# A change to a kernel

A Trainium2 kernel in raw Bass. Each change is traced through the code before it is run; then its result is given, and at the end why.

## The inputs

The reference program's inputs, by name, type and shape:

~~~text
x: float32 [6250, 128]
src: int32 [106250]
dst: int32 [106250]
edge_attr_3: float32 [106250, 3]
edge_attr_64: float32 [106250, 64]
edge_weight: float32 [106250]
L0_gnn_virt_h: float32 [1, 128]
L0_gnn_virt_edge_index: int32 [2, 1]
L0_gnn_Wq: float32 [128, 128]
L0_gnn_bq: float32 [128]
L0_gnn_Wk: float32 [128, 128]
L0_gnn_bk: float32 [128]
L0_gnn_Wv: float32 [128, 128]
L0_gnn_bv: float32 [128]
L1_gnn_W1n: float32 [128, 128]
L1_gnn_b1n: float32 [128]
L1_gnn_W2n: float32 [128, 128]
L1_gnn_b2n: float32 [128]
L1_gnn_W1e: float32 [64, 128]
L1_gnn_b1e: float32 [128]
L1_gnn_W2e: float32 [128, 128]
L1_gnn_b2e: float32 [128]
L1_gnn_gin_eps: float32 []
L1_gnn_rms_w: float32 [128]
L2_gnn_W_up0: float32 [32, 32]
L2_gnn_W_up1: float32 [32, 32]
L2_gnn_mlp_w0: float32 [8, 64]
L2_gnn_mlp_b0: float32 [64]
L2_gnn_mlp_w1: float32 [64, 64]
L2_gnn_mlp_b1: float32 [64]
L2_gnn_mlp_w2: float32 [64, 128]
L2_gnn_mlp_b2: float32 [128]
L2_gnn_W_out0: float32 [64, 32]
L2_gnn_W_out1: float32 [64, 32]
L3_gnn_W_src: float32 [128, 128]
L3_gnn_b_src: float32 [128]
L3_gnn_W_dst: float32 [128, 128]
L3_gnn_b_dst: float32 [128]
L3_gnn_W_v: float32 [128, 128]
L3_gnn_b_v: float32 [128]
~~~

## The kernel

This version passes the check below. Parts that the changes do not touch are left out, as marked.

~~~python
import itertools
from contextlib import ExitStack
import concourse.bass as bass
from concourse import mybir
P = 128
N_NODES = 6250
N_EDGES = 106250
D = 128
BLOCK = 4
STREAMS = 4
X_TILES = 12
N_TILES = -(-N_NODES // P)
GROUP = 4
N_GROUPS = -(-N_EDGES // (P * GROUP))
N_CHUNKS = GROUP * N_GROUPS
USED = -(-N_EDGES // P)
# ... lines 17 to 19 left out
CHUNKS_PAD = CHUNK_TILES * P
ROWS = (N_TILES + 1) * P
N_BLOCKS = -(-N_TILES // BLOCK)
LONG_ROUND = 16
LEAD0, LEAD2 = 7, 6
FULL_TILES = N_NODES // P
REST = N_NODES - FULL_TILES * P
HEADS0, HDIM0 = 8, 16
ED = 64
MUL, NB, RH = 32, 8, 64
SQ3 = 3.0 ** 0.5
AVG = 16.0
# ... lines 32 to 34 left out
LN_EPS = 1e-5
RMS_EPS = 1.1920929e-07
# ... lines 37 to 48 left out
A_NODE = "destinations are numbers of nodes"
# ... lines 50 to 53 left out
    def __init__(self, sem, by=1, base=0):
        self.sem, self.by, self.base, self.at, self.per, self.round = sem, by, base, 0, 0, 0
    def did(self, instruction):
        instruction.then_inc(self.sem, self.by)
        self.at += self.by
        return self, self.at
def wait(engine, *marks):
    last = {}
    for counter, at in marks:
        last[counter] = max(at, last.get(counter, 0))
    for counter, at in last.items():
        engine.wait_ge(counter.sem, counter.round * counter.per + (counter.base + at))
class Phase(ExitStack):
# ... lines 67 to 69 left out
    def sb(self, name, shape, dt=F32):
        return self.enter_context(self.nc.sbuf_tensor(f"{self.tag}_{name}", shape, dt))
    def sem(self, name):
        self.sems.append(self.nc.alloc_semaphore(f"{self.tag}_{name}"))
# ... lines 74 to 79 left out
class Group:
    def __init__(self, i, u, per_round=ROUND):
        self.i, self.u, self.n, self.per_round = i, u, i * per_round + u, per_round
        self.r2 = u % 2
        self.old = lambda k: not isinstance(self.n, int) or self.n >= k
    def at(self, k):
        return self.u % k
    def turn(self, k):
        return self.i * (self.per_round // k) + self.u // k
    def upto(self, k):
        return self.i * self.per_round + (self.u + k + 1)
def pipeline(nc, stages, per_round=ROUND, rounds=(2, N_GROUPS // ROUND)):
    depth = max(lag for lag, _ in stages)
    assert depth <= per_round
    def step(i, v):
        for lag, fn in stages:
            g = Group(i, v - lag, per_round)
            if isinstance(g.n, int) and not 0 <= g.n < N_GROUPS:
                continue
# ... lines 99 to 106 left out
def build(nc, a):
    PE, V, A, G, SP = nc.tensor, nc.vector, nc.scalar, nc.gpsimd, nc.sync
    ENGINES = (PE, V, A, G, SP)
    earlier, cleared = [], Counter(nc.alloc_semaphore("cleared"))
    root = ExitStack()
# ... lines 112 to 118 left out
    q_t = dram("q_t", [ROWS, D])
# ... lines 120 to 124 left out
    def by_tile(table):
        return table.rearrange("(t p) d -> p t d", p=P)
    def carry(engine, sem):
        engine.sem_inc(sem, 1)
    def sb(ctx, name, shape, dt=F32):
        return ctx.enter_context(nc.sbuf_tensor(name, shape, dt))
    x = sb(root, "x", [P, N_TILES, D])
    acc = sb(root, "acc", [P, 2, ROWS])
    xt = sb(root, "xt", [P, N_TILES, D])
    local = sb(root, "local", [P, N_CHUNKS])
    src_c = sb(root, "src_c", [P, CHUNKS_PAD], I32)
    base_of = sb(root, "base_of", [1, N_CHUNKS], I32)
    inv_root_deg = sb(root, "inv_root_deg", [P, N_TILES])
    w_sdv, b_sdv = (sb(root, n, [P, 3 * D]) for n in ("w_sdv", "b_sdv"))
    of_nodes = sb(root, "of_nodes", [P, 7, D])
    w2e, w1n, w2n, w_up, b2e, b2n, rms_w = (of_nodes[:, n, :] for n in range(7))
    w_out = sb(root, "w_out", [P, 2, D])
# ... lines 142 to 148 stand in the diff
    bank = [banks[:, i, :] for i in range(8)]
    def summed_tiles(half, tiles):
        return acc[:, half, tiles.start * P:tiles.stop * P].rearrange("p (t d) -> p t d", d=P)
    def summed_tile(half, tile):
        return acc[:, half, tile * P:(tile + 1) * P]
    def vec_row(v):
        return v.rearrange("(a n) -> a n", a=1).to_broadcast([P, v.shape[0]])
    def vec_col(v):
        return v.rearrange("(n a) -> n a", a=1)
# ... lines 158 to 164 stand in the diff
        d_ints, d_base, d_out = (dma(n) for n in ("d_ints", "d_base", "d_out"))
        ints = sb(ctx, "ints", [P, CHUNK_TILES, 2 * P + 2], I32)
# ... lines 167 to 184 stand in the diff
        iota_i, node_i = sb(ctx, "iota_i", [P, P], I32), sb(ctx, "node_i", [P, 1], I32)
# ... lines 186 to 192 stand in the diff
                        base=0, pattern=[[-1, P]], channel_multiplier=1).then_inc(made_ident, 1)
        cleared = [g.did(G.memset(to[:], 0.0)) for to in (w_up, w_out)]
        cleared.append(g.did(G.memset(acc[:], 0.0)))
        wait(V, m1, m2)
        v.did(V.tensor_copy(node_iota[:], iota_i[:]))
        v.did(V.tensor_scalar(minus_node[:], node_i[:], -1.0, None, ALU.mult))
# ... lines 199 to 206 left out
        m = v.did(V.tensor_scalar(first[:], ints[:, :, 1:2], N_NODES, None, ALU.min))
# ... lines 208 to 211 left out
        m_step = v.did(V.tensor_tensor(step[:], ints[:, :, 0:P], ints[:, :, 1:P + 1], ALU.subtract))
        turned = [(sources, src_c, CHUNKS_PAD, m_sources), (apart, local, N_CHUNKS, m_apart)]
        copied = []
        for n, (lo, (of, to, end, ready)) in enumerate(itertools.product((0, GROUP), turned)):
# ... lines 216 to 223 stand in the diff
            m = pe.did(m)
            end = min(end, hi * P)
            yield V, 0.7
            wait(V, m)
            copied.append(v.did(V.tensor_copy(to[:, lo * P:end], to_bank[:, 0:end - lo * P])))
# ... lines 229 to 236 left out
        for table in (q_t, fdst_t):
            d_out.did(SP.dma_start(table[N_TILES * P:ROWS, :], zeros[:]))
        yield A, 1.0
        wait(A, m_step)
        m = act.did(A.activation(reset[:], step[:], ACT.Copy, scale=STEP))
# ... lines 242 to 245 left out
        closing += [(d_out, d_out.at), base_in, *copied, *cleared]
    def sliced(t, k):
        return t[:, 0:k.size]
    class Stream:
        def __init__(self, ctx, number, n_streams):
            self.ctx, self.number = ctx, number
            self.pe, self.v, self.act, self.g = (Counter(ctx.sem(f"{n}{number}")) for n in ("pe", "v", "act", "g"))
            self.out = Counter(ctx.sem(f"out{number}"), 16)
            self.small = self.sb("small", [P, 5, BLOCK])
            self.stats = self.sb("stats", [P, BLOCK, 6])
            self.mean_var = self.sb("mean_var", [P, BLOCK, 2])
            self.n_banks = 2 if n_streams <= STREAMS else 1
            self.bank = [bank[self.n_banks * number + n % self.n_banks] for n in range(2)]
        def sb(self, name, shape, dt=F32):
            return self.ctx.sb(f"{name}{self.number}", shape, dt)
        def start(self, block):
            self.first = block * BLOCK
            self.size = min(BLOCK, N_TILES - self.first)
            self.own = slice(self.first, self.first + self.size)
            self.last_block = [(c, c.at) for c in (self.pe, self.v, self.act, self.g) if c.at]
            self.last_out = [(self.out, self.out.at)] if self.out.at else []
            self.entered = []
        def enter(self, engine):
            if engine not in self.entered:
                self.entered.append(engine)
                wait(engine, *self.last_block)
        def rows_are_out(self, engine):
            wait(engine, *self.last_out)
# ... lines 274 to 277 left out
        def transpose(self, of, to, n, ready=()):
            yield PE, 0.14 * self.size
            self.enter(PE)
            wait(PE, *ready)
            for j in range(self.size):
                m = PE.transpose(self.bank[n][:, j * P:(j + 1) * P], of(j), ident[:])
# ... lines 284 to 287 left out
            return self.act.did(A.activation(sliced(to, self), self.wide(n), ACT.Copy))
        def project(self, pairs, n, ready):
            yield PE, 0.25 * self.size * len(pairs)
            wait(PE, *ready)
            for j in range(self.size):
                for k, (xt, w) in enumerate(pairs):
                    m = PE.matmul(self.bank[n][:, j * P:(j + 1) * P], xt[:, j, :], w,
                                  start=(k == 0), stop=(k == len(pairs) - 1))
# ... lines 296 to 308 stand in the diff
        def layernorm(self, z, to, ready):
            yield V, 0.35 * self.size
            wait(V, *ready)
            for j in range(self.size):
                m = self.v.did(V.bn_stats(self.stats[:, j, :], z[:, j, :]))
# ... lines 314 to 320 stand in the diff
                                                  op1=ALU.mult))
            yield A, 0.4 * self.size
            self.rows_are_out(A)
            wait(A, m)
            for j in range(self.size):
                m = self.act.did(A.activation(to(j), z[:, j, :], ACT.Identity, scale=self.small[:, 0, j:j + 1],
                                              bias=self.small[:, 4, j:j + 1]))
            return m
        def project2(self, xt, ready, w, bias, to):
            done = []
            for j in range(0, self.size, 2):
# ... lines 332 to 334 left out
                wait(PE, *(ready if j < 2 * self.n_banks else done[-1:]))
# ... lines 336 to 339 left out
                if j == 0:
                    self.enter(V)
                    self.rows_are_out(V)
                wait(V, m)
# ... lines 344 to 350 stand in the diff
                    k.start(b)
                    yield from steps()
            def age(s):
                return chained[s].first if chained[s] else -1
            streams = [Stream(ctx, s, n_streams) for s in range(n_streams)]
            chained = [None] * bool(also) + streams
# ... lines 357 to 363 stand in the diff
                engine, weight = upcoming[s]
                engine_free[engine] = at + weight
                chain_free[s] = at + weight + HAND_OVER
                upcoming[s] = next(chains[s], None)
            if late:
                for e in (PE, V):
                    wait(e, *[(c, c.at) for k in streams for c in (k.pe, k.v, k.act)])
                late(ctx)
            for k in streams:
                for e in ENGINES:
                    wait(e, *[(c, c.at) for c in (k.pe, k.v, k.act, k.g, k.out) if c.at])
            for e in ENGINES:
                wait(e, *closing)
            ctx.end()
    def spread(col, width=D):
        return col.unsqueeze(2).to_broadcast([P, col.shape[1], width])
    def tiles_of(row, n):
        return row.unsqueeze(1).to_broadcast([P, n, row.shape[1]])
    def project_own(ctx, w, bias, table):
        pe, v, out = Counter(ctx.sem("pe_own")), Counter(ctx.sem("v_own")), Counter(ctx.sem("out_own"), 16)
        done = []
        for b in range(N_BLOCKS):
            own = slice(b * BLOCK, min((b + 1) * BLOCK, N_TILES))
            n = own.stop - own.start
            to = bank[b % 6][:, 0:n * P]
            if b >= 6:
                wait(PE, done[b - 6])
            for j in range(n):
                m = PE.matmul(to[:, j * P:(j + 1) * P], xt[:, own.start + j, :], w, start=True, stop=True)
            m = pe.did(m)
            wait(V, m)
            done.append(v.did(V.tensor_tensor(xt[:, own, :], to.rearrange("p (t d) -> p t d", t=n), tiles_of(bias, n), ALU.add)))
            wait(SP, done[-1])
            out.did(SP.dma_start(by_tile(table)[:, own, :], xt[:, own, :]))
        for e in (PE, V):
            wait(e, done[-1])
# ... lines 400 to 426 stand in the diff
            make = counters(ctx)
            pe, v, act = make("pe_z"), make("v_z"), make("act_z")
            turned = bank[7][:, 0:N_TILES * (HEADS0 + 1)].rearrange("p (t h) -> p t h", h=HEADS0 + 1)
            zs, zi = (ctx.sb(n, [P, N_TILES, HEADS0]) for n in ("zs", "zi"))
            deg, root_of = (ctx.sb(n, [P, N_TILES]) for n in ("deg", "root_of"))
# ... lines 432 to 437 left out
            mz = v.did(V.tensor_scalar(zs[:], turned[:, :, 0:HEADS0], 1e-6, None, ALU.add))
# ... lines 439 to 443 left out
            m = act.did(A.activation(root_of[:], deg[:], ACT.Sqrt))
            yield V, 0.4
            wait(V, m)
            m = v.did(V.reciprocal(inv_root_deg[:], root_of[:]))
            normed.append(m)
            closing.append(m)
        def make(k):
            z, t1 = k.sb("z", [P, BLOCK, D]), k.sb("t1", [P, BLOCK, D + 1])
            def by_head(t):
                return t.rearrange("p t (h c) -> p t h c", h=HEADS0)
            def steps():
# ... lines 455 to 462 left out
                m = k.v.did(V.tensor_tensor(by_head(sliced(z, k)), by_head(k.wide(0)),
                                            per_node[0][:, k.own, :].unsqueeze(3).to_broadcast([P, k.size, HEADS0, HDIM0]),
                                            ALU.mult))
# ... lines 466 to 468 left out
                m = k.g.did(G.tensor_tensor(sliced(z, k), sliced(z, k), x[:, k.own, :], ALU.add))
                m = yield from k.layernorm(z, lambda j: x[:, k.first + j, :], [m])
# ... lines 471 to 473 left out
                m = k.g.did(G.tensor_tensor(t1[:, 0:k.size, 1:], x[:, k.own, :], tiles_of(b2e[:], k.size), ALU.add))
# ... lines 475 to 480 left out
                for j in range(k.size):
                    m = k.act.did(A.activation(t1[:, j, 1:], t1[:, j, 1:], ACT.Copy,
                                               scale=inv_root_deg[:, k.first + j:k.first + j + 1]))
# ... lines 484 to 487 left out
        node_phase("after0", make, 7, sums_by_node)
    def after1():
        def make(k):
            h, ht, z, xb, sq = (k.sb(n, [P, BLOCK, D]) for n in ("h", "ht", "z", "xb", "sq"))
            t2 = k.sb("t2", [P, BLOCK, D])
            def steps():
                yield G, 1.4
                k.enter(G)
                mxb = k.g.did(G.tensor_tensor(sliced(xb, k), x[:, k.own, :], tiles_of(b2n[:], k.size), ALU.add))
                yield G, 1.4
                mxe = k.g.did(G.tensor_scalar(sliced(sq, k), x[:, k.own, :], eps1[:], None, ALU.mult))
                yield PE, 0.5 * k.size
                k.enter(PE)
                for j in range(k.size):
                    to = k.bank[0][:, j * P:(j + 1) * P]
                    PE.matmul(to, summed_tile(0, k.first + j), ident[:], start=True, stop=False)
                    m = PE.matmul(to, summed_tile(1, k.first + j), w2e[:], start=False, stop=True)
# ... lines 505 to 508 left out
                for j in range(k.size):
                    m = k.v.did(V.scalar_tensor_tensor(out=z[:, j, :], in0=k.wide(0)[:, j, :],
                                                       scalar=inv_root_deg[:, k.first + j:k.first + j + 1],
                                                       in1=sq[:, j, :], op0=ALU.mult, op1=ALU.add))
                ready = yield from k.transpose(lambda j: z[:, j, :], ht, 0, [m])
                yield PE, 1.0
                wait(PE, ready)
# ... lines 516 to 519 left out
                m = k.act.did(A.activation(sliced(h, k).rearrange("p t d -> p (t d)"), k.flat(1), ACT.Relu,
                                           bias=b1n[:]))
                m = yield from k.project([(h, w2n[:])], 0, [m])
                yield V, 0.7
                wait(V, m, mxb)
                m = k.v.did(V.tensor_tensor(sliced(z, k), k.wide(0), sliced(xb, k), ALU.add))
                yield G, 1.4
                wait(G, m)
                mg = k.g.did(G.tensor_tensor(sliced(xb, k), sliced(z, k), tiles_of(rms_w[:], k.size), ALU.mult))
                yield A, 0.7
                wait(A, m)
                m = k.act.did(A.activation(sliced(sq, k), sliced(z, k), ACT.Square))
# ... lines 532 to 538 stand in the diff
                    m = k.v.did(V.scalar_tensor_tensor(out=z[:, j, :], in0=xb[:, j, :], scalar=k.small[:, 0, j:j + 1],
                                                       in1=x[:, k.first + j, :], op0=ALU.mult, op1=ALU.add))
                m = yield from k.layernorm(z, lambda j: x[:, k.first + j, :], [m])
                ready = yield from k.transpose(lambda j: x[:, k.first + j, :], ht, 1, [m])
                m = yield from k.project([(ht, w_up[:])], 0, [ready])
# ... lines 544 to 551 left out
        node_phase("after1", make, 6)
    def after2():
        def make(k):
            z = k.sb("z", [P, BLOCK, D])
            t3 = k.sb("t3", [P, BLOCK, 2 * D])
            w_sv, b_sv = w_sdv[:, 0:2 * D], b_sdv[:, 0:2 * D]
            def steps():
                yield PE, 0.5 * k.size
                k.enter(PE)
                for j in range(k.size):
                    to = k.bank[0][:, j * P:(j + 1) * P]
                    PE.matmul(to, summed_tile(0, k.first + j), w_out[:, 0, :], start=True, stop=False)
                    m = PE.matmul(to, summed_tile(1, k.first + j), w_out[:, 1, :], start=False, stop=True)
# ... lines 565 to 572 left out
                m = k.v.did(V.tensor_tensor(sliced(z, k), k.wide(0), x[:, k.own, :], ALU.add))
                m = yield from k.layernorm(z, lambda j: x[:, k.first + j, :], [m])
                ready = yield from k.transpose(lambda j: x[:, k.first + j, :], xt[:, k.own, :], 1, [m])
                done = yield from k.project2(lambda j: xt[:, k.first + j, :], [ready], w_sv, b_sv, t3)
# ... lines 577 to 580 left out
        node_phase("after2", make, 6, late=lambda ctx: own_made.append(
            project_own(ctx, w_sdv[:, 2 * D:], b_sdv[:, 2 * D:], fdst_t)))
    def after3():
        inverted, minus, DIRECT = [], [], 3
        def inverses(ctx, closing):
            make = counters(ctx)
            v, act = make("v_i"), make("act_i")
            tiny = ctx.sb("tiny", [P, 1])
            m_tiny = v.did(V.memset(tiny[:], 1e-5))
            minus.append(ctx.sb("minus", [P, P]))
            minus.append(v.did(V.tensor_scalar(minus[0][:], ident[:], -1.0, None, ALU.mult)))
            blocks = [slice(b * BLOCK, min((b + 1) * BLOCK, N_TILES)) for b in range(DIRECT, N_BLOCKS)]
            yield A, 0.65 * len(blocks)
            wait(A, m_tiny)
            ready = [act.did(A.activation(xt[:, own, :], summed_tiles(0, own), ACT.Ln, bias=tiny[:])) for own in blocks]
            yield A, 0.65 * len(blocks)
            for own, m in zip(blocks, ready):
                wait(A, m)
                inverted.append(act.did(A.activation(xt[:, own, :], xt[:, own, :], ACT.Exp, scale=-1.0)))
            closing.append(minus[1])
        def make(k):
            z, y = (k.sb(n, [P, BLOCK, D]) for n in ("z", "y"))
            def steps():
                if k.first < DIRECT * BLOCK:
                    yield V, 3.9
                    k.enter(V)
                    m = k.v.did(V.tensor_scalar(sliced(z, k), summed_tiles(0, k.own), -1.0, -1e-30, ALU.mult, ALU.add))
                    wait(V, m)
                    m = k.v.did(V.reciprocal(sliced(z, k), sliced(z, k)))
                else:
                    yield V, 1.5
                    k.enter(V)
                    n = k.first // BLOCK - DIRECT
                    wait(V, inverted[n])
                    m = k.v.did(V.scalar_tensor_tensor(out=sliced(z, k), in0=summed_tiles(0, k.own), scalar=1e-30,
                                                       in1=xt[:, k.own, :], op0=ALU.add, op1=ALU.mult))
                    wait(V, m)
                    m = k.v.did(V.scalar_tensor_tensor(out=sliced(z, k), in0=sliced(z, k), scalar=2.0, in1=xt[:, k.own, :],
                                                       op0=ALU.subtract, op1=ALU.mult))
# ... lines 620 to 622 left out
                m = k.g.did(G.tensor_tensor(sliced(z, k), sliced(z, k), summed_tiles(1, k.own), ALU.mult))
# ... lines 624 to 626 left out
                for j in range(k.size):
                    to = k.bank[0][:, j * P:(j + 1) * P]
                    PE.matmul(to, z[:, j, :], minus[0][:], start=True, stop=False)
                    m = PE.matmul(to, ident[:], x[:, k.first + j, :], start=False, stop=True)
                m = k.pe.did(m)
                m = yield from k.layernorm(k.wide(0), lambda j: y[:, j, :], [m])
                yield SP, 0.4
                wait(SP, m)
                whole = min(k.size, FULL_TILES - k.first)
                if whole:
                    k.out.did(SP.dma_start(a["out"][k.first * P:(k.first + whole) * P, :]
                                           .rearrange("(t p) d -> p t d", p=P), y[:, 0:whole, :]))
                if whole < k.size:
# ... lines 640 to 645 stand in the diff
            self.ctx, self.sb, self.sem, self.table = ctx, ctx.sb, ctx.sem, table
            self.slots, self.sels, self.width, self.per_round = slots, sels, width, per_round
            self.half = per_round // 2
            self.rounds = (2 * ROUND // per_round, N_GROUPS // per_round)
            self.index_loads = self.rounds[1] - self.rounds[0] + 1
            self.from_ring = self.rounds[0] * per_round - self.half
            self.index = self.sb("index", [P, per_round * GROUP], I32)
            self.s_index = [self.sem(f"index{h}") for h in range(2)]
            self.rows = self.sb("rows", [P, slots, GROUP, width + own]) if rows is None else rows
            self.sel = self.sb("sel", [P, sels, GROUP, P]) if sel is None else sel
            self.s_rows = [self.sem(f"rows{u}") for u in range(slots)]
# ... lines 657 to 662 left out
            for to, of in fixed:
                SP.dma_start(to, of).then_inc(self.s_load, 16)
# ... lines 665 to 671 left out
        def indices(self, g):
            if g.u % self.half or not g.old(self.from_ring - self.half):
                return
            if isinstance(g.n, int) and g.n + self.half >= N_GROUPS:
# ... lines 676 to 680 left out
            SP.dma_start(self.index[:, other * half:(other + 1) * half],
                         src_c[:, ds((g.n + self.half) * GROUP, half)]).then_inc(self.s_index[other], 16)
        def gather(self, g, s_free, s_ahead=None, lead=0):
            self.indices(g)
            u = g.at(self.slots)
            h = g.u // self.half % 2
            from_ring = g.old(self.from_ring)
            if g.u % self.half == 0 and from_ring:
                G.wait_ge(self.s_index[h], (g.turn(self.per_round) - self.rounds[0] + 1 + h) * 16)
            if g.old(self.slots):
                G.wait_ge(s_free, g.upto(-self.slots))
            if s_ahead is not None and g.old(lead):
                G.wait_ge(s_ahead, g.upto(-lead))
# ... lines 694 to 701 stand in the diff
            return self.rows[:, g.at(self.slots)]
# ... lines 703 to 709 stand in the diff
            if g.old(self.sels):
                self.summed(V, g, -self.sels)
            V.tensor_tensor(self.place_of_sel(g),
                            iota.unsqueeze(1).to_broadcast([P, GROUP, P]),
                            local[:, ds(g.n * GROUP, GROUP)].unsqueeze(2).to_broadcast([P, GROUP, P]),
                            ALU.is_equal).then_inc(self.s_sel, 1)
        def selector(self, in_place=False):
            away = None if in_place else self.sb("away", [P, GROUP, P])
            s_away = self.sem("away")
            def distance(g):
# ... lines 720 to 724 left out
                to = self.place_of_sel(g) if in_place else away
                for i in range(GROUP):
                    m = A.activation(to[:, i, :], node_iota[:], ACT.Abs,
                                     bias=local[:, ds(g.n * GROUP + i, 1)], scale=-1.0)
                m.then_inc(s_away, 1)
            def at_zero(g):
# ... lines 731 to 733 left out
                A.activation(self.place_of_sel(g), self.place_of_sel(g) if in_place else away[:], ACT.Relu, bias=ones_col[:], scale=-1.0
# ... lines 735 to 738 left out
        def scatter(self, g, parts):
            for i in range(GROUP):
                n_bank, col = self.place(g, i)
                if i % 2 == 0 and g.old(2):
                    PE.wait_ge(self.s_added[i + 1], g.upto(-2))
                for k, rows in enumerate(parts(i)):
                    m = PE.matmul(bank[n_bank][0:rows.shape[1], col + k * P:col + (k + 1) * P], rows,
# ... lines 746 to 748 left out
        def add(self, i, s_scaled=None):
            def stage(g):
                if i == 0:
                    self.bases_to = self.bases(g, DVE_ENGINE)
                n_bank, col = self.place(g, i)
# ... lines 754 to 763 left out
                to = acc[:, :, ds(self.bases_to[i], P)]
                V.tensor_tensor(to, to, bank[n_bank][:, col:col + W].rearrange("p (k d) -> p k d", k=2), ALU.add
                                ).then_inc(self.s_added[i], 1)
            return stage
        def bases(self, g, engine):
            _, bases = nc.values_load_multi_w_load_instructions(
                base_of[0:1, ds(g.n * GROUP, GROUP)], engines=(engine,), min_val=0, max_val=N_NODES - 1,
                skip_runtime_bounds_check_because=A_NODE)
            return bases
        def run(self, stages, stored=()):
# ... lines 774 to 776 left out
            for e in ENGINES:
# ... lines 778 to 784 left out
    def quad(b, width=P):
        return bank[b][:, 0:GROUP * width].rearrange("p (i d) -> p i d", i=GROUP)
    def edges0():
        with Phase(nc, "e0", earlier) as ctx:
# ... lines 789 to 813 left out
            def load_queries(g):
                bases = ps.bases(g, SP_ENGINE)
                if not g.old(1):
                    wait(SP, *own_made[0])
                if g.old(QS):
                    SP.wait_ge(s_q, g.upto(-QS))
                for i in range(GROUP):
                    SP.dma_start(q_rows[:, g.at(QS), i, :], q_t[ds(bases[i], P), :]).then_inc(s_q_rows[g.at(QS)], 16)
            def turn(g):
                A.wait_ge(s_near[g.at(SPAN)], (g.turn(SPAN) + 1) * 16)
                if g.old(1):
                    A.wait_ge(s_t, g.upto(-1))
                A.activation(apart[:], near[:, g.at(SPAN)], ACT.Abs, bias=minus_node[:]).then_inc(s_apart, 1)
                A.wait_ge(s_apart, g.upto(0))
                if g.old(2):
                    A.wait_ge(s_q, g.upto(-2))
                    A.wait_ge(s_kept[g.r2], g.turn(2) * 16)
                A.activation(sel_t[:, g.r2], apart[:], ACT.Relu, bias=ones_col[:], scale=-1.0).then_inc(s_t, 1)
# ... lines 832 to 835 left out
            def queries_to_edges(g):
                PE.wait_ge(s_t, g.upto(0))
                PE.wait_ge(s_q_rows[g.at(QS)], (g.turn(QS) + 1) * 64)
# ... lines 839 to 844 left out
            def products(g):
# ... lines 846 to 849 left out
                V.tensor_tensor(prod[:], ps.row(g)[:, :, 0:D], quad(B_Q[g.r2]), ALU.mult
                                ).then_inc(s_prod, 1)
            def dot(g):
# ... lines 853 to 855 left out
                V.tensor_reduce(dots[:], prod[:].rearrange("p i (h c) -> p (i h) c", c=HDIM0), AX.X, ALU.add
                                ).then_inc(s_dots, 1)
            def score(g):
# ... lines 859 to 865 left out
                of = clip[:, g.r2, :].rearrange("p (i h) -> p i h", i=GROUP)
                A.activation(msg[:, g.at(SPAN), :, D:D + HEADS0], of, ACT.Exp, scale=0.25)
                if g.old(2):
                    A.wait_ge(s_msg, g.upto(-2))
                A.activation(scores(g), of, ACT.Exp, scale=0.25).then_inc(s_score, 1)
            def scores(g):
                return bank[B_S[g.r2]][:, 0:GROUP * HEADS0].rearrange("p (i h) -> p i h", i=GROUP)
            def message(g):
                V.wait_ge(s_score, g.upto(0))
                V.tensor_tensor(msg[:, g.at(SPAN), :, 0:D].rearrange("p i (h c) -> p i h c", c=HDIM0),
                                ps.row(g)[:, :, D:2 * D].rearrange("p i (h c) -> p i h c", c=HDIM0),
                                scores(g).unsqueeze(3).to_broadcast([P, GROUP, HEADS0, HDIM0]),
                                ALU.mult).then_inc(s_msg, 1)
# ... lines 879 to 883 left out
            later = [(w_sdv[:, n * D:(n + 1) * D], a[f"W_{name}_t"]) for n, name in enumerate(("src", "v", "dst"))]
            later += [(b_sdv[:, n * D:(n + 1) * D], vec_row(a[f"L3_gnn_b_{name}"])) for n, name in enumerate(("src", "v", "dst"))]
            loads = [(w2e[:], a["L1_gnn_W2e"]), (w1n[:], a["L1_gnn_W1n"]), (w2n[:], a["L1_gnn_W2n"]),
                      (b2e[:], vec_row(a["L1_gnn_b2e"])), (b2n[:], vec_row(a["L1_gnn_b2n"])),
                      (rms_w[:], vec_row(a["L1_gnn_rms_w"])), (b1n[:], vec_col(a["L1_gnn_b1n"])),
                      (eps1[:], a["gin_eps"].to_broadcast([P, 1])), (w_up[0:MUL, 0:MUL], a["L2_gnn_W_up0"])]
            loads += [(w_up[MUL + c:P:3, MUL + MUL * c:2 * MUL + MUL * c], a["L2_gnn_W_up1"]) for c in range(3)]
            loads += [(raw[rows, half, :], a[f"L2_gnn_W_{of}"]) for rows, half, of in (
# ... lines 892 to 896 left out
            def load_weights(g):
                if isinstance(g.n, int):
                    for n, (to, of) in enumerate(loads[2 * g.n:2 * g.n + 2], 2 * g.n):
                        if n == first_later:
                            wait(SP, *own_made[0])
                        SP.dma_start(to, of).then_inc(s_w, 16)
            def make_weights(g):
                if not isinstance(g.n, int) or g.n != ROUND + 2:
                    return
                V.wait_ge(s_w, 16 * len(loads))
                V.tensor_scalar(w_up[:], w_up[:], MUL ** -0.5, None, ALU.mult).then_inc(s_made, 1)
                V.tensor_scalar(eps1[:], eps1[:], 1.0, None, ALU.add).then_inc(s_made, 1)
                scale = (2 * MUL) ** -0.5 / AVG
                V.tensor_scalar(w_out[0:2 * MUL, 0, 0:MUL], raw[0:2 * MUL, 0, :], scale, None, ALU.mult).then_inc(s_made, 1)
                for c, (lo, half) in enumerate(((2 * MUL, 0), (0, 1), (2 * MUL, 1))):
                    for row, factor in ((lo, scale * SQ3), (lo + MUL, scale)):
                        V.tensor_scalar(w_out[row:row + MUL, half, MUL + c:P:3], raw[row:row + MUL, half, :], factor,
                                        None, ALU.mult).then_inc(s_made, 1)
            ps.run([(0, gather), (1, load_queries), (2, queries_to_edges), (5, sums), (6, ps.add(0)), (4, message),
                    (6, ps.add(1)), (3, products), (6, ps.add(2)), (3, dot), (6, ps.add(3)), (3, score),
                    (2, keep), (1, turn), (3, distance), (3, at_zero), (0, load_weights),
                    (0, make_weights)],
                   [(s_w, 16 * len(loads)), (s_made, 9), *((sem, N_GROUPS // 2 * 16) for sem in s_kept)])
    def edges1():
        with Phase(nc, "e1", earlier) as ctx:
# ... lines 922 to 949 left out
            def hidden(g):
                PE.wait_ge(s_attr[g.at(ATTRS)], (g.turn(ATTRS) + 1) * 16)
# ... lines 952 to 957 left out
            def weighted(g):
                A.wait_ge(s_h, g.upto(0))
                ps.have_rows(A, g)
                for i in range(GROUP):
                    m = A.activation(ps.row(g)[:, i, D + 1:], bank[B_H[g.r2]][:, i * P:(i + 1) * P], ACT.Relu,
                                     scale=ps.row(g)[:, i, 0:1])
# ... lines 964 to 974 left out
            def radial(g):
                if not isinstance(g.n, int) or g.n % 2 or g.n // 2 >= CHUNK_TILES:
# ... lines 977 to 983 left out
                m = v.did(V.tensor_tensor(squares, part, part, ALU.mult))
                wait(V, m)
                m = v.did(V.tensor_reduce(norm, squares.rearrange("p c e -> p e c"), AX.X, ALU.add))
                mc = v.did(V.tensor_scalar(clipped, length, 0.0, 1.0, ALU.max, ALU.min))
                mi = v.did(V.tensor_scalar(inside, length, 1.0, NB ** 0.5, ALU.is_le, ALU.mult))
                wait(A, m)
                m = act.did(A.activation(norm, norm, ACT.Sqrt))
                wait(A, mc, *([(d_emb, d_emb.at)] if q else []))
                for j in range(NB):
                    me = act.did(A.activation(emb[:, j, :], clipped, ACT.Square, scale=float(1 - NB),
                                              bias=node_iota[:, j:j + 1]))
                wait(A, me)
                me = act.did(A.activation(emb, emb, ACT.Exp, scale=-0.5))
                wait(V, m)
                m = v.did(V.tensor_scalar(norm, norm, 1e-12, None, ALU.add))
# ... lines 999 to 1001 left out
                m = v.did(V.tensor_tensor(squares, part, norm.unsqueeze(1).to_broadcast([P, 3, P]), ALU.mult))
# ... lines 1003 to 1007 left out
                me = v.did(V.tensor_tensor(emb, emb, inside.unsqueeze(1).to_broadcast([P, NB, P]), ALU.mult))
# ... lines 1009 to 1022 left out
            ps.run([(0, gather), (0, load_attr), (1, hidden), (3, sums), (2, weighted), (4, ps.add(0)), (4, ps.add(1)),
                    (4, ps.add(2)), (4, ps.add(3)), (2, select), (0, radial)],
                   [(d_emb.sem, CHUNK_TILES * 32), (d_rhat.sem, CHUNK_TILES * 16)])
    def edges2():
        with Phase(nc, "e2", earlier) as ctx:
# ... lines 1028 to 1031 left out
            rows, sel = (xt[:, of, :].rearrange("p (s i) e -> p s i e", i=GROUP) for of in (slice(0, 32), slice(32, 48)))
# ... lines 1033 to 1046 left out
            ps = EdgePass(ctx, up_t, D, fixed=fixed, slots=8, sels=4, sel=sel, rows=rows, per_round=LONG_ROUND)
# ... lines 1048 to 1070 left out
            def hidden1(g):
                PE.wait_ge(s_emb[g.at(EMBS)], (g.turn(EMBS) + 1) * 16)
# ... lines 1073 to 1078 left out
            def silu1(g):
# ... lines 1080 to 1082 left out
                A.activation(h1[:, g.r2, :], hidden_bank(g, 0), ACT.Silu, bias=b0[:]).then_inc(s_silu1, 1)
# ... lines 1084 to 1088 left out
            def silu2(g):
# ... lines 1090 to 1092 left out
                for h in range(2):
                    units = slice(h * RH, (h + 1) * RH)
                    m = A.activation(h2[0:RH, g.r2, h * 2 * P:(h + 1) * 2 * P], hidden_bank(g, 1)[units, :], ACT.Silu,
                                     bias=b1[units, :])
# ... lines 1097 to 1115 left out
            def by_direction(g):
# ... lines 1117 to 1119 left out
                V.tensor_tensor(u_c, vectors(g), direction(g), ALU.mult).then_inc(s_u_c, 1)
            def by_scalars(g):
# ... lines 1122 to 1126 left out
                V.tensor_tensor(message(g)[:, :, 0:MUL], quad(B_W[g.r2])[:, :, 0:MUL], scalars(g), ALU.mult)
                V.tensor_tensor(by_s, quad(B_W[g.r2])[:, :, MUL:2 * MUL], scalars(g), ALU.mult
                                ).then_inc(s_by_s, 1)
            def dot(g):
# ... lines 1131 to 1133 left out
                V.tensor_reduce(u, u_c.rearrange("p i c k -> p i k c"), AX.X, ALU.add).then_inc(s_u, 1)
# ... lines 1135 to 1153 left out
    def edges3():
        with Phase(nc, "e3", earlier) as ctx:
# ... lines 1156 to 1173 left out
            V.tensor_scalar(minus[:], ident[:], -1.0, None, ALU.mult).then_inc(start, 1)
# ... lines 1175 to 1182 left out
            def load_far(g):
                bases = ps.bases(g, SP_ENGINE)
                if not g.old(1):
                    wait(SP, *own_made[1])
# ... lines 1187 to 1195 left out
            def both_ends(g):
                ps.have_rows(PE, g)
                PE.wait_ge(s_t[g.at(SPAN)], (g.turn(SPAN) + 1) * 16)
                PE.wait_ge(s_far[g.r2], (g.turn(2) + 1) * 64)
# ... lines 1200 to 1213 left out
            def leaky(g):
                V.wait_ge(s_taken, g.upto(0))
                V.scalar_tensor_tensor(out=bank[B_A[g.r2]], in0=bank[B_A[g.r2]], scalar=0.2,
                                       in1=logit[:, g.at(SPAN), :], op0=ALU.mult, op1=ALU.max).then_inc(s_l, 1)
# ... lines 1218 to 1222 left out
            def forward(g):
                V.wait_ge(s_kept, g.upto(0))
                V.wait_ge(s_resets[g.r2], (g.turn(2) + 1) * 16)
                if g.old(1):
                    V.wait_ge(s_top, g.upto(-1))
                V.tensor_tensor_scan(bank[B_A[g.r2]], resets[:, g.r2, 0:EDGES], bank[B_A[g.r2]],
                                     top_before(g), ALU.add, ALU.max).then_inc(s_run, 1)
            def backward(g):
# ... lines 1231 to 1234 left out
                V.tensor_tensor_scan(top[:, g.at(SPAN), ::-1], resets[:, g.r2, EDGES:0:-1], bank[B_A[g.r2]][:, ::-1],
                                     LOW, ALU.add, ALU.max).then_inc(s_top, 1)
            def shrinks(g):
# ... lines 1238 to 1240 left out
                A.activation(rise[:], top_before(g), ACT.Relu, bias=top[:, g.at(SPAN), 0:1], scale=-1.0).then_inc(s_rise, 1)
# ... lines 1242 to 1244 left out
                A.activation(shrink[:, g.r2:g.r2 + 1], rise[:], ACT.Exp, scale=-1.0).then_inc(s_shrink, 1)
            def scaled(g):
# ... lines 1247 to 1250 left out
                to = acc[:, :, ds(bases[0], 1)]
                A.activation(to, to, ACT.Copy, scale=shrink[:, g.r2:g.r2 + 1]).then_inc(s_scaled, 1)
# ... lines 1253 to 1267 left out
            def message(g):
                V.wait_ge(s_exp, g.upto(0))
                values = ps.row(g)[:, :, D:2 * D]
                V.tensor_tensor(values, values, quad(B_D[g.r2]), ALU.mult).then_inc(s_msg, 1)
# ... lines 1272 to 1327 left out
~~~

## The check

Each version is built for the chip and then run in the instruction-level simulator with its race detector on. The run must end, and the outputs must be finite and agree with the reference within bounds. A version can fail by a data race, a semaphore race, a deadlock, NaN or inf, wrong values, a read of memory that it has not written, or a refusal by the build. The simulator fills memory that was never written with NaN and refuses most reads of bytes that still belong to an earlier tile.

## Change 1, to the kernel above

~~~diff
--- before.py
+++ after.py
@@ -142,7 +142,7 @@
     b1n, eps1 = sb(root, "b1n", [P, 1]), sb(root, "eps1", [P, 1])
     ident = sb(root, "ident", [P, P])
     node_iota = sb(root, "node_iota", [P, P])
-    ones_col = sb(root, "ones_col", [P, 1])
+    ones_col, ln_eps, rms_eps = (sb(root, n, [P, 1]) for n in ("ones_col", "ln_eps", "rms_eps"))
     minus_node = sb(root, "minus_node", [P, 1])
     zeros = sb(root, "zeros", [P, P])
     banks = root.enter_context(nc.psum_tensor("banks", [P, 8, 512], F32))
@@ -158,7 +158,7 @@
     def counters(ctx):
         return lambda name, by=1: Counter(ctx.sem(name), by)
     own_made, w_qkv, b_qkv = [], w_sdv, b_sdv
-    def tables(ctx, closing, loaded_x, loaded_qkv, made_ident, cleared_x):
+    def tables(ctx, closing, loaded_x, loaded_kv, loaded_b, loaded_q, made_ident, cleared_x):
         make = counters(ctx)
         pe, v, act, g = make("pe"), make("v"), make("act"), make("g")
         dma = lambda name: make(name, 16)
@@ -167,18 +167,30 @@
         whole, rest = N_CHUNKS // P, N_CHUNKS % P
         m_ints = v.did(V.memset(ints[:, whole:, :], 0))
         m_base = v.did(V.memset(base_of[:, USED:], 0))
-        for lo, sem in zip(range(0, FULL_TILES, X_TILES), loaded_x):
-            (SP if lo else A).dma_start(x[:, lo:lo + X_TILES, :], a["x"][lo * P:(lo + X_TILES) * P, :]
-                                        .rearrange("(t p) d -> p t d", p=P)).then_inc(sem, 16)
+        def load_x(engine, n):
+            lo = n * X_TILES
+            engine.dma_start(x[:, lo:lo + X_TILES, :], a["x"][lo * P:(lo + X_TILES) * P, :]
+                             .rearrange("(t p) d -> p t d", p=P)).then_inc(loaded_x[n], 16)
+        def load_w(n, name, sem):
+            A.dma_start(w_qkv[:, n * D:(n + 1) * D], a[f"L0_gnn_W{name}"]).then_inc(sem, 16)
+        def load_b(n, name, sem):
+            A.dma_start(b_qkv[:, n * D:(n + 1) * D], vec_row(a[f"L0_gnn_b{name}"])).then_inc(sem, 16)
+        load_w(0, "k", loaded_kv)
+        load_w(1, "v", loaded_kv)
+        load_b(0, "k", loaded_b)
+        load_b(1, "v", loaded_b)
+        load_w(2, "q", loaded_q)
+        load_b(2, "q", loaded_q)
         G.memset(x[:, FULL_TILES:, :], 0.0).then_inc(cleared_x, 1)
-        SP.wait_ge(cleared_x, 1)
-        SP.dma_start(x[0:REST, FULL_TILES, :], a["x"][FULL_TILES * P:N_NODES, :]).then_inc(loaded_x[-1], 16)
-        for n, name in enumerate(("k", "v", "q")):
-            A.dma_start(w_qkv[:, n * D:(n + 1) * D], a[f"L0_gnn_W{name}"]).then_inc(loaded_qkv, 16)
-            A.dma_start(b_qkv[:, n * D:(n + 1) * D], vec_row(a[f"L0_gnn_b{name}"])).then_inc(loaded_qkv, 16)
+        load_x(SP, 0)
+        load_x(SP, 1)
         wait(SP, m_ints)
         d_ints.did(SP.dma_start(ints[:, 0:whole, :], a["int_rows"][0:whole * P, :].rearrange("(q p) e -> p q e", p=P)))
         ints_in = d_ints.did(SP.dma_start(ints[0:rest, whole, :], a["int_rows"][whole * P:N_CHUNKS, :]))
+        load_x(SP, 2)
+        load_x(SP, 3)
+        SP.wait_ge(cleared_x, 1)
+        SP.dma_start(x[0:REST, FULL_TILES, :], a["x"][FULL_TILES * P:N_NODES, :]).then_inc(loaded_x[-1], 16)
         wait(SP, m_base)
         with nc.allow_non_contiguous_dma(reason="one destination of each chunk, once"):
             base_in = d_base.did(SP.dma_start(base_of[:, 0:USED], a["int_rows"][0:USED, 1:2].rearrange("c a -> a c")))
@@ -186,7 +198,8 @@
         m1 = g.did(G.iota(iota_i[:], pattern=[[1, P]], base=0, channel_multiplier=0))
         m2 = g.did(G.iota(node_i[:], pattern=[[1, 1]], base=0, channel_multiplier=1))
         m3 = g.did(G.memset(ident[:], 0.0))
-        g.did(G.memset(ones_col[:], 1.0))
+        for to, value in ((ones_col, 1.0), (ln_eps, LN_EPS), (rms_eps, RMS_EPS)):
+            g.did(G.memset(to[:], value))
         m_zeros = g.did(G.memset(zeros[:], 0.0))
         wait(G, m3)
         G.affine_select(out=ident[:], in_=ident[:], compare_op=ALU.not_equal, fill=1.0,
@@ -216,8 +229,7 @@
             hi = min(lo + GROUP, CHUNK_TILES)
             to_bank = bank[6 + n % 2]
             yield PE, 0.14 * (hi - lo)
-            if n == 0:
-                PE.wait_ge(made_ident, 1)
+            PE.wait_ge(made_ident, 1)
             wait(PE, ready, *copied[n - 2:n - 1])
             for q in range(lo, hi):
                 m = PE.transpose(to_bank[:, (q - lo) * P:(q - lo + 1) * P], of[:, q, :], ident[:])
@@ -296,13 +308,10 @@
             return self.pe.did(m)
         def inverse_root(self, of, factor, eps, ready):
             col, root_of = (self.small[:, n, 0:self.size] for n in (0, 1))
-            yield V, 0.15
-            wait(V, *ready)
-            m = self.v.did(V.tensor_scalar(col, of, factor, eps, ALU.mult, ALU.add))
             yield A, 0.25
             self.enter(A)
-            wait(A, m)
-            m = self.act.did(A.activation(root_of, col, ACT.Sqrt))
+            wait(A, *ready)
+            m = self.act.did(A.activation(root_of, of, ACT.Sqrt, bias=eps[:], scale=factor))
             yield V, 0.25
             wait(V, m)
             return self.v.did(V.reciprocal(col, root_of))
@@ -314,7 +323,7 @@
             wait(V, m)
             for j in range(self.size):
                 m = self.v.did(V.bn_aggr(self.mean_var[:, j, :], self.stats[:, j, :]))
-            m = yield from self.inverse_root(self.mean_var[:, 0:self.size, 1], 1.0, LN_EPS, [m])
+            m = yield from self.inverse_root(self.mean_var[:, 0:self.size, 1], 1.0, ln_eps, [m])
             wait(V, m)
             m = self.v.did(V.scalar_tensor_tensor(out=self.small[:, 4, 0:self.size], in0=self.mean_var[:, 0:self.size, 0],
                                                   scalar=-1.0, in1=self.small[:, 0, 0:self.size], op0=ALU.mult,
@@ -344,7 +353,7 @@
                 done.append(self.v.did(V.tensor_tensor(to[:, j:j + n, :], ps[:, 0:n * 2 * D].rearrange("p (t d) -> p t d", t=n),
                                                        tiles_of(bias, n), ALU.add)))
             return done
-    def node_phase(tag, make, n_streams=STREAMS, also=None, begin=0.0, late=None):
+    def node_phase(tag, make, n_streams=STREAMS, also=None, begin=0.0, late=None, also_begin=0.0):
         with Phase(nc, tag, earlier) as ctx:
             def blocks(k, steps):
                 for b in range(k.number, N_BLOCKS, n_streams):
@@ -357,7 +366,7 @@
             closing = []
             chains = ([also(ctx, closing)] if also else []) + [blocks(k, make(k)) for k in streams]
             upcoming = [next(chain) for chain in chains]
-            chain_free, engine_free = [0.0] * bool(also) + [begin] * n_streams, {e: 0.0 for e in ENGINES}
+            chain_free, engine_free = [also_begin] * bool(also) + [begin] * n_streams, {e: 0.0 for e in ENGINES}
             while any(upcoming):
                 at, _, s = min((max(chain_free[s], engine_free[step[0]]), age(s), s)
                                for s, step in enumerate(upcoming) if step)
@@ -400,27 +409,32 @@
         return [done[-1], (out, out.at)]
     def project0():
         loaded_x = [nc.alloc_semaphore(f"loaded_x{n}") for n in range(FULL_TILES // X_TILES + 1)]
-        loaded_qkv, made_ident, cleared_x = (nc.alloc_semaphore(n) for n in ("loaded_qkv", "made_ident", "cleared_x"))
+        loaded_kv, loaded_b, loaded_q, made_ident, cleared_x = (
+            nc.alloc_semaphore(n) for n in ("loaded_kv", "loaded_b", "loaded_q", "made_ident", "cleared_x"))
         def make(k):
             kv = k.sb("kv", [P, BLOCK, 2 * D])
             def steps():
                 yield PE, 0.1
                 if k.first == 0:
                     PE.wait_ge(made_ident, 1)
-                    PE.wait_ge(loaded_qkv, 96)
+                    PE.wait_ge(loaded_kv, 32)
                 for n in range(k.first // X_TILES, (k.first + k.size - 1) // X_TILES + 1):
                     PE.wait_ge(loaded_x[n], 16)
                 if k.first == 0:
                     yield V, 0.1
-                    V.wait_ge(loaded_qkv, 96)
+                    V.wait_ge(loaded_b, 32)
                 ready = yield from k.transpose(lambda j: x[:, k.first + j, :], xt[:, k.own, :], 0)
                 done = yield from k.project2(lambda j: xt[:, k.first + j, :], [ready], w_qkv[:, 0:2 * D], b_qkv[:, 0:2 * D], kv)
                 yield SP, 0.4
                 wait(SP, *done)
                 k.out.did(SP.dma_start(by_tile(kv_t)[:, k.own, :], sliced(kv, k)))
             return steps
-        node_phase("proj0", make, 3, lambda ctx, closing: tables(ctx, closing, loaded_x, loaded_qkv, made_ident, cleared_x),
-                   6.0, lambda ctx: own_made.append(project_own(ctx, w_qkv[:, 2 * D:], b_qkv[:, 2 * D:], q_t)))
+        def queries(ctx):
+            for e in (PE, V):
+                e.wait_ge(loaded_q, 32)
+            own_made.append(project_own(ctx, w_qkv[:, 2 * D:], b_qkv[:, 2 * D:], q_t))
+        node_phase("proj0", make, 6, lambda ctx, closing: tables(ctx, closing, loaded_x, loaded_kv, loaded_b, loaded_q, made_ident, cleared_x),
+                   late=queries, also_begin=8.0)
     def after0():
         per_node, normed = [], []
         def sums_by_node(ctx, closing):
@@ -532,7 +546,7 @@
                 yield V, 0.7
                 wait(V, m)
                 m = k.v.did(V.tensor_reduce(k.small[:, 2, 0:k.size], sliced(sq, k), AX.X, ALU.add))
-                m = yield from k.inverse_root(k.small[:, 2, 0:k.size], 1.0 / D, RMS_EPS, [m])
+                m = yield from k.inverse_root(k.small[:, 2, 0:k.size], 1.0 / D, rms_eps, [m])
                 yield V, 1.2
                 wait(V, m, mg)
                 for j in range(k.size):
@@ -640,6 +654,8 @@
                     k.out.did(SP.dma_start(a["out"][FULL_TILES * P:N_NODES, :], y[0:REST, whole, :]))
             return steps
         node_phase("after3", make, 6, inverses)
+    def edges_of(g, i):
+        return P if not isinstance(g.n, int) else min(P, max(0, N_EDGES - (g.n * GROUP + i) * P))
     class EdgePass:
         def __init__(self, ctx, table, width, slots=ROUND, fixed=(), sels=SPAN, own=0, cleared=False,
                      per_round=ROUND, sel=None, rows=None):
@@ -694,8 +710,11 @@
             carry(G, self.s_carry)
             for i in range(GROUP):
                 at = (g.u % self.per_round) * GROUP + i
-                index = self.index[:, at:at + 1] if from_ring else src_c[:, g.n * GROUP + i:g.n * GROUP + i + 1]
-                G.indirect_dma_start(out=self.rows[:, u, i, 0:self.width], out_offset=None, in_=self.table,
+                n = edges_of(g, i)
+                if not n:
+                    continue
+                index = self.index[0:n, at:at + 1] if from_ring else src_c[0:n, g.n * GROUP + i:g.n * GROUP + i + 1]
+                G.indirect_dma_start(out=self.rows[0:n, u, i, 0:self.width], out_offset=None, in_=self.table,
                                      in_offset=bass.IndirectOffsetOnAxis(ap=index, axis=0)
                                      ).then_inc(self.s_rows[u], 16)
         def row(self, g):
@@ -703,7 +722,8 @@
         def place_of_sel(self, g):
             return self.sel[:, g.at(self.sels)]
         def have_rows(self, engine, g):
-            engine.wait_ge(self.s_rows[g.at(self.slots)], (g.turn(self.slots) + 1) * 64)
+            engine.wait_ge(self.s_rows[g.at(self.slots)],
+                           g.turn(self.slots) * 64 + 16 * sum(edges_of(g, i) > 0 for i in range(GROUP)))
         def summed(self, engine, g, k):
             engine.wait_ge(self.s_sums[-1], g.upto(k))
         def select(self, g, iota):
~~~

### Trace

1. The hunks in order.
- Root: `ln_eps` and `rms_eps`, two new `[P,1]` SBUF tensors.
- `tables`: takes `loaded_kv`, `loaded_b`, `loaded_q`. All weight loads go on the A queue. All x loads go on SP, around the `ints` loads.
- Constants: G memsets three columns instead of one.
- Transposes of `ints`: `PE.wait_ge(made_ident, 1)` on every trip.
- `inverse_root`: the V `tensor_scalar` goes, and the A Sqrt takes `bias=eps[:], scale=factor`. Two callers pass tiles.
- `node_phase`: `also_begin`.
- `project0`: 6 streams instead of 3, begin 0.0, `also_begin=8.0`, split semaphores, `queries` as `late`.
- `edges_of`, `gather`, `have_rows`: short or skipped gathers in the last group, and a matching count on `s_rows`.

2. x loads. `FULL_TILES` = 6250 // 128 = 48, `REST` = 106, `X_TILES` = 12, so `loaded_x` has 48 // 12 + 1 = 5 semaphores. `load_x` runs for n = 0, 1, 2, 3 at tiles 0, 12, 24, 36, each adding 16 to its own semaphore. Tile 48 adds 16 to `loaded_x[4]` after `SP.wait_ge(cleared_x, 1)`. Consumers wait for `loaded_x[n]` at 16 with n from `k.first // X_TILES`: block 0 uses n = 0, block 6 (tiles 24 to 27) n = 2, block 12 (tile 48) n = 4. Could SP block for ever? It waits for `m_ints` (a V memset emitted first), then `cleared_x` (a G memset behind nothing), then `m_base`. None needs SP, so this closes.

3. Weights. `loaded_kv` gets 16 + 16 from W_k and W_v, `loaded_b` 32 from the two biases, `loaded_q` 32 from W_q and b_q. PE waits for `loaded_kv` at 32 and reads `w_qkv[:, 0:2D]`. V waits for `loaded_b` at 32 and reads `b_qkv[:, 0:2D]`. `queries` waits on both PE and V for `loaded_q` at 32 before reading columns 2D on. The Trainium skill's page on DMA warns that a partial count of a shared semaphore does not tell which transfer landed. Here each wait is for the full total, so that warning is met.

4. Only the stream with `k.first == 0` waits for the weights. Can another of the six streams put a matmul or bias add ahead? All streams start with free time 0.0 and PE as first step. The tuple's second entry is the age, so stream 0 (age 0) goes first, and PE's queue holds its waits before any transpose. Stream 0's V step becomes ready just after 0.1. Another stream reaches a V bias add only after its PE wait, transpose, evacuation and project2 steps, which is later. V's wait is therefore queued first. `tables` issues PE work only from 8.0 and has its own `made_ident` wait on each trip.

5. Banks with six streams. `n_banks` becomes 1 because 6 > 4, so stream s has bank s, banks 0 to 5. `tables` uses 6 and 7. Within one stream, transpose and project2 now share a bank: does the first matmul overwrite an unread transpose? `wait(PE, *(ready if j < 2 * self.n_banks else done[-1:]))` holds j = 0 for the evacuation and j = 2 for the previous V add. The next block's transpose is held by `enter(PE)` on the stream's counters. `project_own` follows the `late` waits on all pe, v and act counts, so its reuse of banks 0 to 5 is ordered. Three extra `kv` tiles cost 12 KiB. The root tensors are near 120 KiB of about 208, so space is not in doubt.

6. `ln_eps` and `rms_eps`. G writes them through `g.did` before the `cleared` memsets of the same counter. `closing` has `*cleared`, and every engine executes `wait(e, *closing)` at the phase end. Their first reads are A's Sqrt in after0 and after1, later phases. The operand is a `[P,1]` fp32 SBUF column, which the Trainium skill's ScalarE page allows as bias, applied as func(scale * in + bias). The values match: var + LN_EPS, and sum / D + RMS_EPS.

7. Hazards in `small`. The removed V op took `wait(V, *ready)` with it; A now waits for `ready`, the last `bn_aggr` or the `tensor_reduce`. A writes `small[:,1]`; its earlier reader, the rms reciprocal in after1, precedes the layernorm's `bn_aggr` on the V counter, so A's wait covers it. V's reciprocal writes `small[:,0]` after the Sqrt, and the A reads of that column in the preceding layernorm have lower act counts. The later `scalar_tensor_tensor` reading `mean_var` waits for the reciprocal. These close.

8. Last group. `N_GROUPS` = ceil(106250 / 512) = 208. Group 207 starts at edge 105984, leaving 266: `edges_of` gives 128, 128, 10, 0. `gather` then issues three DMAs, 48, and `have_rows` asks turn * 64 + 48. For static early groups and dynamic ones both sides are 64.

9. Do both sides see group 207 the same way? If its gather ran in the dynamic loop while its reader ran in the static drain, four DMAs (64) would meet a wait of 48, and the reader could pass before all had landed. The loop body of `pipeline` is left out. The printed guard `isinstance(g.n, int) and g.n + self.half >= N_GROUPS` in `indices`, called from `gather`, has meaning only if gathers near the end have integer numbers. That supports a static last part, with both sides at 48, but does not prove it. 208 = 13 * 16 is an exact multiple of `LONG_ROUND`.

10. Unwritten rows. Partitions 10 to 127 of chunk 2 and all of chunk 3 keep the slot's previous turn's rows, which were written and freed through `s_free`. They are finite, and padding edges were already excluded from the sums by `local`. No read of unwritten memory follows. `index[0:10, at:at+1]` lies inside the loaded half. Whether `run` waits for full `s_rows` totals is in left-out lines; the printed uses all go through `have_rows`.

11. Forecast. The start-up reordering, the shared banks and the Sqrt bias are ordered by lines quoted. The riskiest new access is the read of group 207's rows, held by `turn * 64 + 16 * sum(...)`, right if the last groups are static, as the guard in `indices` indicates. Otherwise a race on `s_rows` comes first. A pass is the likelier result.

Verdict before the run: it passes the check (chance of passing: 66 in 100).

### Result

The version passed the check. It also gave the right result on a Trainium2 chip.

## Why change 1 passed

A near version failed with a semaphore race:

~~~text
SemaphoreRace: DVE (I-299) waits for semaphore $120 proj0_out1 >= 16, which can be met by SP (I-137) (incremented it to 16) and also by SP (I-241) (incremented it to 32): on hardware the wait may pass after either.
~~~

From that version to this one:

~~~diff
--- before.py
+++ after.py
@@ -264,5 +264,4 @@
             self.pe, self.v, self.act, self.g = (Counter(ctx.sem(f"{n}{number}")) for n in ("pe", "v", "act", "g"))
             self.out = Counter(ctx.sem(f"out{number}"), 16)
-            self.places = 1
             self.small = self.sb("small", [P, 5, BLOCK])
             self.stats = self.sb("stats", [P, BLOCK, 6])
@@ -277,6 +276,5 @@
             self.own = slice(self.first, self.first + self.size)
             self.last_block = [(c, c.at) for c in (self.pe, self.v, self.act, self.g) if c.at]
-            out = self.out.at - 16 * (self.places - 1)
-            self.last_out = [(self.out, out)] if out > 0 else []
+            self.last_out = [(self.out, self.out.at)] if self.out.at else []
             self.entered = []
         def enter(self, engine):
@@ -415,8 +413,6 @@
             nc.alloc_semaphore(n) for n in ("loaded_kv", "loaded_b", "loaded_q", "made_ident", "cleared_x"))
         def make(k):
-            places = k.sb("kv", [P, 2, BLOCK, 2 * D])
-            k.places = 2
+            kv = k.sb("kv", [P, BLOCK, 2 * D])
             def steps():
-                kv = places[:, k.out.at // 16 % 2]
                 yield PE, 0.1
                 if k.first == 0:
@@ -438,5 +434,5 @@
                 e.wait_ge(loaded_q, 32)
             own_made.append(project_own(ctx, w_qkv[:, 2 * D:], b_qkv[:, 2 * D:], q_t))
-        node_phase("proj0", make, 3, lambda ctx, closing: tables(ctx, closing, loaded_x, loaded_kv, loaded_b, loaded_q, made_ident, cleared_x),
+        node_phase("proj0", make, 6, lambda ctx, closing: tables(ctx, closing, loaded_x, loaded_kv, loaded_b, loaded_q, made_ident, cleared_x),
                    late=queries, also_begin=8.0)
     def after0():
~~~

The easiest place to break is the reuse of each stream's `kv` tile while its DMA to `kv_t` may be in flight. In the passing version a stream has one `kv`, and before V overwrites it project2 calls `self.rows_are_out(V)`. That waits on `self.last_out = [(self.out, self.out.at)] if self.out.at else []`, the full total of every store the stream has issued. No later store can be issued until V has passed that wait and written `kv`, because SP does `wait(SP, *done)` first. So only one store of `out` is ever in flight at the wait.

The near version had two places and waited for `self.out.at - 16 * (self.places - 1)`, one store behind the newest. Two stores of one semaphore could then be in flight, and the message shows the effect: the wait `proj0_out1 >= 16` can be met by the SP increment that made 16 or by the one that made 32. The DMA page of the Trainium skill gives the chip's reason: two DMAs in flight sharing one semaphore can fill the count before the first has landed.

With 6 streams instead of 3, the overlap comes from more streams, each on one bank (0 to 5), with `tables` on 6 and 7.

The trace in hindsight. The forecast was right. The trace covered weights, banks, `small` and the last group, but did not examine the `out` wait before V overwrites `kv`, the place the near version's message concerns; step 5 mentions the `kv` tiles only for space. Recounted: 5 `loaded_x` semaphores, 32 for each weight semaphore, 208 groups, 266 edges left giving 128, 128, 10, 0, and 48 against 48; three extra `kv` tiles are 3 * 4 * 256 * 4 = 12 KiB. Steps 5, 9 and 10 leaned on left-out lines (parts of `transpose` and `project2`, the body of `pipeline`, `run`); step 9 inferred that the last groups are static. The pass settles in the simulator the doubt on `s_rows`, and the chip run gave the right result.

To carry over. When a change alters the number of streams or buffers behind a DMA store, check that the wait before reuse asks for the semaphore's full issued total, or that every increment it leaves out is ordered after the wait or after the increments it counts, since a wait one store behind with two unordered stores in flight on one semaphore is ambiguous.
